# A change to a kernel

A Trainium2 kernel in raw Bass. Each change is traced through the code before it is run; then its result is given, and at the end why.

## The inputs

From the reference program:

~~~python
kernel_name = 'mk_metaformer_d1_conv_nchw768_r4_6ead0f'
~~~

The reference program's inputs, by name, type and shape:

~~~text
x: float32 [8, 192, 16, 16]
L0_conv_Wq: float32 [192, 192]
L0_conv_Wk: float32 [192, 192]
L0_conv_Wv: float32 [192, 192]
L0_conv_Wo_w: float32 [192, 192]
L0_conv_Wo_b: float32 [192]
L0_conv_rel_pos_bias: float32 [12, 225]
L0_conv_rel_coords: int32 [64, 64]
L0_ffn_Ws: float32 [192, 9]
L0_ffn_bs: float32 [9]
L0_ffn_W1: float32 [9, 192, 768]
L0_ffn_b1: float32 [9, 768]
L0_ffn_W2: float32 [9, 768, 192]
L0_ffn_b2: float32 [9, 192]
~~~

## The kernel

This version passes the check below. Parts that the changes do not touch are left out, as marked.

~~~python
from contextlib import ExitStack
import concourse.bass as bass
from concourse import mybir
F32 = mybir.dt.float32
F16 = mybir.dt.float16
I32 = mybir.dt.int32
U32 = mybir.dt.uint32
ALU = mybir.AluOpType
ACT = mybir.ActivationFunctionType
AX = mybir.AxisListType.X
B, C, IMG = 8, 192, 16
WS, NH = 8, 12
HD = C // NH
L = WS * WS
T = 128
# ... lines 16 to 21 left out
TBL = (2 * WS - 1) ** 2
TH = (TBL + 1) // 2
HG = 4
RG = HG * HD
GW = HG * L
HEAD_GROUPS = (0, 2, 1)
NP = NH // 2
PAIRS = [g * HG // 2 + n for g in HEAD_GROUPS for n in range(HG // 2)]
# ... lines 30 to 32 left out
S_SCALE = 1.0 / float(HD) ** 0.5
# ... lines 34 to 48 left out
def packed_transposes(pe, bank, rows, ident16):
    for block in range(4):
        mm = pe.transpose(bank[:, block, :], rows[:, block * 128:(block + 1) * 128], ident16[:, :])
# ... lines 52 to 58 left out
def build(nc, x, Wq, Wk, Wv, Wo_w, Wo_b, rpb, rel, Ws, bs, W1, b1, W2, b2, out):
# ... lines 60 to 62 left out
    b1_rows = nc.dram_tensor("b1_rows", (2, NE, FF), F16, kind="Internal").ap()
    bias_by_head = nc.dram_tensor("bias_by_head", (NH, L, L), F32, kind="Internal").ap()
# ... lines 65 to 128 left out
def attention(nc, g):
# ... lines 130 to 135 left out
    x, Wo_b, rpb, rel, Ws, bs, W1, b1, W2, b2 = (
        g[n] for n in ("x", "Wo_b", "rpb", "rel", "Ws", "bs", "W1", "b1", "W2", "b2"))
    mats = [g["Wq"], g["Wk"], g["Wv"], g["Wo_w"]]
    bias_by_head, b1_rows = g["bias_by_head"], g["b1_rows"]
    VB = 4
    XI = 2
    HOT_E, WATT_E = NE - 6, NE - 2
    SB = 3
    HP = 32
    LG = L // 4
    PR = 2 * HD
    with ExitStack() as ctx:
# ... lines 148 to 160 left out
        sc = sb("sc", [128, SB, NH * L], F32)
# ... lines 162 to 165 left out
        bias = sb("bias", [128, NH * L], F32)
# ... lines 167 to 169 left out
        mask8 = sb("mask8", [128, 2 * HG], F32)
        mask = sb("mask", [128, HG], F32)
        parity = sb("parity", [128, 2], F32)
        tab16 = sb("tab16", [TH, 2, 2, HP], F16)
        minus_row = sb("minus_row", [128, 1], F32)
# ... lines 175 to 179 left out
        mx = sb("mx", [128, 2, NH], F32)
        rden = sb("rden", [128, NH], F32)
# ... lines 182 to 193 left out
        HL = L // 2
        idx = [xhl[:, :, :].rearrange("p t c -> p (t c)")[:, 0:2 * HL * L].bitcast(I32),
            x2_room[:, :, :, :].rearrange("p t b c -> p (t b c)")[:, NT * C - HL * L:NT * C].bitcast(I32)]
        room = xhT[:, :, :, :].rearrange("p t b n -> p (t b n)").bitcast(F32)
        tab = room[0:NH, 0:2 * TH]
# ... lines 199 to 206 left out
        hot = w2flat[0:TH, HOT_E * per_e:HOT_E * per_e + 2 * L * L].rearrange("p (k l m) -> p k l m", k=2, l=L)
        away = sc[:, :, :].rearrange("p s c -> p (s c)").bitcast(F16)[:, 0:2 * HL * L].rearrange(
            "p (i c) -> p i c", i=2)
        bias_rows = pT[:, :, :, :].rearrange("p s n q -> p (s n q)")[:, 0:2 * 8 * L].rearrange(
# ... lines 211 to 221 left out
        idx_loaded = [sem("idx_loaded0"), sem("idx_loaded1")]
        tab_mm = sem("tab_mm")
        small_loaded = sem("small_loaded")
        tab_loaded = sem("tab_loaded")
# ... lines 226 to 233 left out
        consts = sem("consts")
        dve_consts = sem("dve_consts")
        tails_ready = sem("tails_ready")
        wt_mm = sem("wt_mm")
        wt_kept = sem("wt_kept")
        small_hi = sem("small_hi")
# ... lines 240 to 242 left out
        hot_ready = sem("hot_ready")
        bias_mm = sem("bias_mm")
        bias_kept = sem("bias_kept")
        bias_stored = sem("bias_stored")
        away_ready = sem("away_ready")
# ... lines 248 to 298 left out
        PE_PROGRAM = (("weights_to_keys_0", 4), ("x_to_tokens", 0), ("attended_to_channels", 5),
                      ("weights_to_keys_1", 4), ("project_values", 1), ("xh_to_channels", 7),
                      ("output_projection", 5), ("project", 1), ("attend", 4), ("even_scores", 2),
                      ("normed_to_channels", 0), ("logits", 7), ("odd_scores", 2))
        ACT_PROGRAM = (("keep_x", 0), ("keep_attendedT", 5), ("scale_w2", 1), ("keep_values_0", 1), ("cast_w1", 1),
                       ("weightsT_0", 4), ("keep_xhT", 7), ("cast_w2", 1), ("xh_high", XH_LAG), ("keep_queries", 1),
                       ("exponentials", 3), ("keep_normedT", 0), ("scale_w1", 0))
        DVE_PROGRAM = (("add_bias", 3), ("statistics_1", 0), ("row_max", 3), ("keep_values_1", 1), ("weightsT_1", 4),
                       ("xh", XH_LAG), ("normed", 0), ("residual", 5), ("normalise", 4), ("keep_logits", 7),
                       ("head_blocks", 1))
        POOL_PROGRAM = (("softmax_shift", 3), ("split_w1", 2), ("xh_low", 6), ("split_w2", 1))
        STEPS = NT + 1 + max(lag for program in (PE_PROGRAM, ACT_PROGRAM, DVE_PROGRAM, POOL_PROGRAM)
                             for _, lag in program)
        HALVES = 2 * (NE - 1)
        FIRST_SPLIT = 1
        STEPS = max(STEPS, FIRST_SPLIT + HALVES + max(lag for _, lag in POOL_PROGRAM))
        WEIGHT_STAGES = ("scale_w1", "cast_w1", "scale_w2", "cast_w2", "split_w1", "split_w2")
        BIAS_BANKS = (p_s[:, 0:512], p_s[:, 512:1024])
        def values(h):
            return p_v[h * L:(h + 1) * L, 0:C].rearrange("p (w n d) -> p w n d", w=2, n=NP)
        def score_cols(place):
            return slice(place * GW, (place + 1) * GW)
        def stages(step, program, functions):
            by_name = {f.__name__: f for f in functions}
            for name, lag in program:
                if name in WEIGHT_STAGES:
                    half = step - FIRST_SPLIT - lag
                    if 0 <= half < HALVES:
                        by_name[name](half // 2, half % 2)
                elif 0 <= step - lag < NT:
                    by_name[name](step - lag)
        def ahead(stage, t, other):
            names = [name for name, _ in PE_PROGRAM]
# ... lines 332 to 337 stand in the diff
                for half in range(2):
                    sp.dma_start(stage[half * LC:(half + 1) * LC, MIX, :], weights[128:C]).then_inc(loaded, 16)
            def image(b):
                if b >= XI:
                    sp.wait_ge(xT_mm, TPI * (b - XI + 1))
                sp.dma_start(xin[:, b % XI, :, :],
# ... lines 344 to 366 stand in the diff
                sp.dma_start(wsr[place:place + 1, BIAS, :], bs.unsqueeze(0)).then_inc(small_loaded, 16)
            sp.dma_start(b1stage, b1).then_inc(small_loaded, 16)
            for half in range(2):
                sp.dma_start(b2stage[half * ER:half * ER + NE, :], b2).then_inc(small_loaded, 16)
            image(1)
            sp.wait_ge(consts0, 9)
            sp.dma_start(w1s[LC:128, :, BIAS, :], zeros[LC:128, :].unsqueeze(1).to_broadcast([128 - LC, NE, FF])
                         ).then_inc(w1_zeroed, 16)
            def load_main(e):
                if e >= 2:
                    sp.wait_ge(w1_lo, e - 1)
                if e == NE - 1:
                    sp.wait_ge(tail_lo, e)
                sp.dma_start(main_stage(e), W1[e][0:128]).then_inc(main_loaded[e % 2], 16)
            def load_tail(e):
                if e >= 2:
                    sp.wait_ge(tail_lo, e - 1)
                for half in range(2):
                    sp.dma_start(tail_stage(e)[half * LC:(half + 1) * LC, :], W1[e][128:C]
                                 ).then_inc(tail_loaded[e % 2], 16)
            def load_w2(e):
                if e >= 2:
                    sp.wait_ge(w2_lo, 2 * (e - 1))
                if e + 1 >= HOT_E:
                    sp.wait_ge(bias_mm, 1)
                    sp.wait_ge(wt_mm, 4)
                sp.dma_start(w2_stage(e), W2[e].rearrange("(f p) c -> p f c", p=128)).then_inc(w2_loaded[e % 2], 16)
            def copy_tail(e):
                sp.wait_ge(tail_hi, e + 1)
                sp.dma_start(w1s[0:LC, e, BIAS, :], w1s[0:LC, e, MIX, :]
                             ).then_inc(tails_copied if e else first_tail_copied, 16)
            for e in range(2):
# ... lines 399 to 406 stand in the diff
            sp.wait_ge(b1_parked, 16)
            for half in range(2):
                sp.dma_start(w1s[LC + half:LC + half + 1, :, BIAS, :], b1_rows[half:half + 1, :, :]
                             ).then_inc(b1_stored, 16)
            for e in range(2, NE):
                if e + 1 < B:
                    image(e + 1)
                if e < NE - 1:
                    load_main(e)
                    load_w2(e)
                    load_tail(e)
                else:
                    load_w2(e)
                    load_tail(e)
                    load_main(e)
                copy_tail(e - 2)
            copy_tail(NE - 2)
            for i, (a, b) in enumerate(((0, NT - 4), (NT - 4, NT))):
                sp.wait_ge(xh_lo, b)
                sp.wait_ge(tails_ready, 2)
# ... lines 427 to 437 left out
        def gpsimd_part(pool):
# ... lines 439 to 455 left out
            pool.affine_select(out=mask8[:, :], in_=mask8[:, :], compare_op=ALU.is_ge, fill=0.0, base=0,
                               pattern=[[-HD, 2 * HG]], channel_multiplier=1).then_inc(consts0, 1)
            pool.wait_ge(consts0, 14)
            pool.affine_select(out=mask8[:, :], in_=mask8[:, :], compare_op=ALU.is_ge, fill=0.0, base=HD - 1,
                               pattern=[[HD, 2 * HG]], channel_multiplier=-1).then_inc(consts0, 1)
            pool.wait_ge(consts0, 15)
            pool.tensor_tensor(mask[:, :], mask8[:, 0:HG], mask8[:, HG:2 * HG], ALU.add).then_inc(consts0, 1)
            pool.wait_ge(consts0, 16)
            pool.tensor_tensor(parity[:, :], mask[:, 0:2], mask[:, 2:HG], ALU.add).then_inc(consts0, 1)
            pool.iota(minus_row[:, :], [[0, 1]], base=0, channel_multiplier=-1,
# ... lines 466 to 482 left out
            pool.memset(ones16[:, :], 1.0).then_inc(consts, 1)
            def softmax_shift(t):
                pool.wait_ge(s_max, t + 1)
                s = sc[:, t % SB, :].rearrange("p (h m) -> p h m", h=NH)
                pool.tensor_tensor(s, s, mx[:, t % 2, :].unsqueeze(2).to_broadcast([128, NH, L]),
# ... lines 488 to 522 left out
            for step in range(STEPS):
                if step == 4:
                    pool.dma_start(ys[0:NT * T, :].rearrange("(t p) c -> p t c", p=T),
                                   zeros[:, 0:2 * C].bitcast(F32).unsqueeze(1).to_broadcast([128, NT, C])
                                   ).then_inc(ys_zeroed, 16)
                if step < NT + XH_LAG:
                    deviations(step)
                stages(step, POOL_PROGRAM, (softmax_shift, xh_low, split_w1, split_w2))
        def scalar_part(act, tile):
            for i in range(2):
                act.dma_start(idx[i], rel.rearrange("l m -> (l m)")[i * HL * L:(i + 1) * HL * L].unsqueeze(0)
                              .to_broadcast([128, HL * L])).then_inc(idx_loaded[i], 16)
            def keep_weights():
                for m, bank in enumerate((p_qk, p_v, p_t[0], p_t[1])):
                    act.wait_ge(wt_mm, m + 1)
                    by_half = bank[0:CH, 0:2 * C].rearrange("p (k o) -> p k o", k=2)
                    if m == 1:
                        act.activation(wT[:, :, C:C + RG], by_half[:, :, 128:C], ACT.Copy)
                        act.activation(wT[:, :, C + RG:2 * C], by_half[:, :, 0:128], ACT.Copy).then_inc(wt_kept, 1)
                    else:
                        act.activation(wT[:, :, m * C:(m + 1) * C] if m < 3 else woT[0:CH, :, :], by_half, ACT.Copy
# ... lines 544 to 549 stand in the diff
                act.wait_ge(small_loaded, 16 * 10)
# ... lines 551 to 566 stand in the diff
            def keep_normedT(t):
                act.wait_ge(xnT_mm, t + 1)
                if t >= 2:
                    act.wait_ge(qk_mm, t - 1)
                    act.wait_ge(v_mm, t - 1)
                act.activation(xnT[:, t % 2, :, :], p_n[0:CH, 0:2 * T].rearrange("p (k n) -> p k n", k=2),
                               ACT.Copy).then_inc(xnT_ready, 1)
            def keep_queries(t):
                act.wait_ge(qk_mm, t + 1)
                if t >= 2:
# ... lines 577 to 584 stand in the diff
                    act.wait_ge(pv_mm, t - VB + 1)
                if t == 0:
                    act.wait_ge(dve_consts, 11)
                act.activation(v2[0:L, t % VB, :, :, 0, 0:HD], values(0), ACT.Copy).then_inc(v_kept[0], 1)
            def exponentials(t):
                act.wait_ge(s_sub, t + 1)
                act.activation(sc[:, t % SB, :], sc[:, t % SB, :], ACT.Exp).then_inc(p_ready, 1)
            def weightsT_0(t):
                act.wait_ge(pT_mm[0], t + 1)
                if t >= 2:
                    act.wait_ge(pv_mm, t - 1)
                act.activation(pT[:, t % 2, 0:3, :], p_t[0][:, 0:3 * T].rearrange("p (n q) -> p n q", n=3), ACT.Copy
                               ).then_inc(pT_kept[0], 1)
            def keep_attendedT(t):
                act.wait_ge(oT_mm, t + 1)
                if t >= 1:
                    act.wait_ge(wo_mm, t)
                act.activation(oT[0:CH, :, :], p_n[0:CH, 0:2 * T].rearrange("p (k n) -> p k n", k=2),
                               ACT.Copy).then_inc(oT_ready, 1)
            def xh_high(t):
                act.wait_ge(xh_ready, t + 1)
                act.activation(xhl[:, t, C:HW], xhf[:, 128:C], ACT.Copy)
                act.activation(xhl[:, t, 0:C], xhf[:, :], ACT.Copy).then_inc(xh_hi, 1)
            def keep_xhT(t):
# ... lines 609 to 614 left out
                act.activation(xhT[:, t, :, :], p_n[:, 0:2 * T].bitcast(F16).rearrange("p (b n) -> p b n", b=4),
                               ACT.Copy).then_inc(xhT_ready, 1)
            def scale_w1(e, tail):
                if tail:
                    act.wait_ge(tail_loaded[e % 2], 16 * 2 * (e // 2 + 1))
                    act.activation(tail_stage(e), tail_stage(e), ACT.Copy, scale=SF).then_inc(w1_scaled, 1)
                else:
                    act.wait_ge(main_loaded[e % 2], 16 * (e // 2 + 1))
                    if e >= 1:
                        act.wait_ge(w1_lo, e)
                    act.activation(main_stage(e), main_stage(e), ACT.Copy, scale=SF).then_inc(w1_scaled, 1)
            def cast_w1(e, tail):
                act.wait_ge(w1_scaled, 2 * e + tail + 1)
                if tail:
                    act.activation(w1s[:, e, MIX, :], tail_stage(e), ACT.Copy).then_inc(tail_hi, 1)
                else:
                    act.activation(w1s[:, e, HI, :], main_stage(e), ACT.Copy).then_inc(w1_hi, 1)
            def scale_w2(e, half):
                if half == 0:
                    act.wait_ge(w2_loaded[e % 2], 16 * (e // 2 + 1))
                    if e >= 1:
                        act.wait_ge(w2_lo, 2 * e - 1)
                r = slice(half * NF // 2, (half + 1) * NF // 2)
                act.activation(w2_stage(e)[:, r, :], w2_stage(e)[:, r, :], ACT.Copy, scale=SF).then_inc(w2_scaled, 1)
            def cast_w2(e, half):
# ... lines 640 to 650 stand in the diff
                                           keep_attendedT, xh_high, keep_xhT, scale_w1, cast_w1, scale_w2, cast_w2))
                if 0 <= step - DRAIN_STEP < DRAIN:
                    tile(step - DRAIN_STEP)
        def vector_part(dve, tile):
            dve.memset(tab[:, :], 0.0).then_inc(dve_consts, 1)
            dve.memset(wsr[LC:128, BIAS, :], 0.0).then_inc(dve_consts, 1)
            dve.memset(b2stage[:, :], 0.0).then_inc(dve_consts, 1)
            dve.memset(v2[:, 0:2, :, :, :, :], 0.0).then_inc(dve_consts, 1)
            dve.memset(tab16[:, :, :, :], 0.0).then_inc(dve_consts, 1)
            def more_constants():
                dve.memset(v2[:, 2:VB, :, :, :, :], 0.0).then_inc(dve_consts, 1)
                dve.memset(oT[CH:CH + 1, 0, :], 1.0).then_inc(dve_consts, 1)
                dve.wait_ge(dve_consts, 7)
                for h in range(2):
                    for w in range(2):
                        dve.memset(v2[64 * h:64 * h + 64, :, w, :, h, HD], 1.0).then_inc(dve_consts, 1)
            def tails():
                dve.wait_ge(away_ready, 2)
                dve.memset(xhl[:, :, ONE:XW], 0.0).then_inc(tails_ready, 1)
                dve.wait_ge(tails_ready, 1)
                dve.memset(xhl[:, :, ONE:ONE + 2], 1.0).then_inc(tails_ready, 1)
            def table_low():
                dve.wait_ge(small_hi, 1)
                dve.tensor_tensor(tab16[:, :, 1, 0:NH], p_s[0:TH, 0:2 * NH].rearrange("p (k h) -> p k h", k=2),
                                  tab16[:, :, 0, 0:NH], ALU.subtract).then_inc(small_lo, 1)
            def small_weights():
                dve.wait_ge(small_hi, 4)
                dve.wait_ge(consts, 1)
                for lo, src, hi in (
                        (ws16[:, LO, :], wsr[:, HI, :], ws16[:, HI, :]),
                        (ws16[LC:128, MIX, :], wsr[LC:128, MIX, :], ws16[LC:128, MIX, :]),
                        (ws16[LC:LC + 1, BIAS, :], wsr[LC:LC + 1, BIAS, :], ws16[LC:LC + 1, BIAS, :]),
                        (b2s[ER:2 * ER, :], b2stage[ER:2 * ER, :], b2s[ER:2 * ER, :]),
                        (b1hl[:, 1, :], b1stage, b1hl[:, 0, :])):
                    dve.scalar_tensor_tensor(out=lo, in0=src, scalar=SF, in1=hi, op0=ALU.mult,
                                             op1=ALU.subtract).then_inc(small_lo, 1)
                dve.tensor_scalar(pid[ER:2 * ER, :], pid[ER:2 * ER, :], float(-ER), None, ALU.add
                                  ).then_inc(pid_ready, 1)
# ... lines 689 to 700 stand in the diff
                    dve.wait_ge(xnT_mm, t)
                dve.tensor_scalar(blocks(xn[:, :]), x2[:, t], mv[:, t % 2, 0, 0:1], rstd[:, t % 2, 0:1],
                                  ALU.subtract, ALU.mult).then_inc(xn_ready, 1)
            def statistics_1(t):
                dve.wait_ge(x_kept, t + 1)
                dve.bn_stats(stat[:, 0, t % 2, :], x2[:, t]).then_inc(stat1, 1)
                dve.wait_ge(stat1, t + 1)
                dve.bn_aggr(mv[:, t % 2, 0, :], stat[:, 0, t % 2, :]).then_inc(mv1, 1)
            def head_blocks(t):
                dve.wait_ge(qk_mm, t + 1)
                dve.wait_ge(q_kept, t + 1)
                if t >= 2:
                    dve.wait_ge(s_mm, t - 1)
                for dst, keys in ((ka, p_qk[:, 2 * T:3 * T]), (kc, p_qk[RG:2 * RG, T:2 * T])):
                    rows = 128 if dst is ka else RG
                    shape = [rows, 2, 2, L]
                    blk = dve.tensor_tensor(
                        dst[:, t % 2, :, :, :],
                        keys.rearrange("p (w m) -> p w m", w=2).unsqueeze(2).to_broadcast(shape),
                        parity[128 - rows:128, :].unsqueeze(1).unsqueeze(3).to_broadcast(shape), ALU.mult)
                blk.then_inc(kbd_ready, 1)
            def keep_values_1(t):
                dve.wait_ge(v_mm, t + 1)
                if t == 0:
                    dve.wait_ge(dve_consts, 11)
# ... lines 726 to 728 left out
            def add_bias(t):
# ... lines 730 to 735 left out
                dve.scalar_tensor_tensor(out=sc[:, t % SB, :], in0=p_s[:, 0:NH * L], scalar=S_SCALE,
                                         in1=bias[:, :], op0=ALU.mult, op1=ALU.add).then_inc(s_biased, 1)
            def row_max(t):
# ... lines 739 to 741 left out
                dve.tensor_reduce(mx[:, t % 2, :], sc[:, t % SB, :].rearrange("p (h m) -> p h m", h=NH), AX, ALU.max
# ... lines 743 to 749 left out
            def normalise(t):
                dve.wait_ge(pv_mm, t + 1)
                heads = p_v[:, 0:NH * VW].rearrange("p (h d) -> p h d", h=NH)
                if t >= 1:
                    dve.wait_ge(o_norm, t)
                dve.reciprocal(rden[:, :], heads[:, :, HD]).then_inc(rden_ready, 1)
                dve.wait_ge(rden_ready, t + 1)
                if t >= 1:
                    dve.wait_ge(oT_mm, t)
                dve.tensor_tensor(on[:, :].rearrange("p (h d) -> p h d", h=NH), heads[:, :, 0:HD],
                                  rden[:, :].unsqueeze(2).to_broadcast([128, NH, HD]), ALU.mult).then_inc(o_norm, 1)
            def residual(t):
                dve.wait_ge(wo_mm, t + 1)
                dve.scalar_tensor_tensor(out=x2[:, t], in0=blocks(p_x[:, 0:C]), scalar=1.0, in1=x2[:, t],
                                         op0=ALU.mult, op1=ALU.add).then_inc(x2_ready, 1)
                dve.wait_ge(x2_ready, t + 1)
                dve.bn_stats(stat[:, 1, t % 2, :], x2[:, t]).then_inc(stat2, 1)
                dve.wait_ge(stat2, t + 1)
                dve.bn_aggr(mv[:, t % 2, 1, :], stat[:, 1, t % 2, :]).then_inc(mv2, 1)
            def xh(t):
                dve.wait_ge(rstd_ready, t + XH_LAG + 1)
                if t >= 1:
                    dve.wait_ge(xh_hi, t)
                    dve.wait_ge(xh_lo, t)
                dve.tensor_scalar(blocks(xhf[:, :]), x2[:, t], mv[:, t % 2, 1, 0:1], rstd[:, t % 2, 1:2],
                                  ALU.subtract, ALU.mult).then_inc(xh_ready, 1)
# ... lines 776 to 785 stand in the diff
                    small_weights()
                stages(step, DVE_PROGRAM, (statistics_1, normed, head_blocks, keep_values_1, add_bias, row_max,
                                           weightsT_1, normalise, residual, xh, keep_logits))
                if 0 <= step - DRAIN_STEP < DRAIN:
                    tile(step - DRAIN_STEP)
        def tensor_part(pe, tile):
            pe.wait_ge(consts, 1)
            def transpose_weights():
                pe.wait_ge(watt_loaded, 16 * 4)
                for m, bank in enumerate((p_qk, p_v, p_t[0], p_t[1])):
                    for k in range(2):
                        for r in range(2):
# ... lines 798 to 803 stand in the diff
                                      ident[0:NH, 0:NH])
                mm.then_inc(tab_mm, 1)
# ... lines 806 to 812 stand in the diff
                            for j in range(4):
                                first = j * LG + b * LG // 2
                                mm = pe.matmul(bank[HP * j:HP * (j + 1), :], tab16[:, k, a, :],
                                               hot[:, k, first:first + LG // 2, :].rearrange("p l m -> p (l m)"),
                                               start=(k == 0 and a == 0), stop=(k == 1 and a == 1))
                mm.then_inc(bias_mm, 1)
            def bank_read(stage, t, readers):
                for other, read, per_tile in readers:
                    n = ahead(stage, t, other)
                    if n >= 1:
                        pe.wait_ge(read, per_tile * n)
            def x_to_tokens(t):
                b = t // TPI
                pe.wait_ge(x_loaded[b % XI], 16 * (b // XI + 1))
                bank_read("x_to_tokens", t, P_X_READ)
                for k in range(2):
                    cols = xin[:, b % XI, k, (t % TPI) * T:(t % TPI + 1) * T]
                    mm = pe.transpose(p_x[:, k * CH:(k + 1) * CH], cols, ident[0:CH, 0:CH])
                mm.then_inc(xT_mm, 1)
            def normed_to_channels(t):
                pe.wait_ge(xn_ready, t + 1)
                bank_read("normed_to_channels", t, P_N_READ)
                for k in range(2):
                    mm = pe.transpose(to_windows(p_n[0:CH, k * T:(k + 1) * T]), xn[:, k * CH:(k + 1) * CH],
                                      ident[:, :])
                mm.then_inc(xnT_mm, 1)
            def project(t):
                pe.wait_ge(xnT_ready, t + 1)
                if t == 0:
                    pe.wait_ge(wt_kept, 4)
                if t >= 1:
                    pe.wait_ge(q_kept, t)
                    pe.wait_ge(kbd_ready, t)
                for c in range(3):
                    for k in range(2):
# ... lines 848 to 855 stand in the diff
                    pe.wait_ge(wt_kept, 4)
                bank_read("project_values", t, P_V_READ)
                by_parity = wT[:, :, 2 * C:3 * C].rearrange("p k (n h d) -> p k h n d", n=NP, h=2)
                for w in range(2):
                    for k in range(2):
                        for h in range(2):
                            mm = pe.matmul(p_v[h * L:(h + 1) * L, w * CH:(w + 1) * CH],
                                           xnT[:, t % 2, k, w * L:(w + 1) * L], by_parity[:, k, h, :, :],
                                           start=(k == 0), stop=(k == 1))
                mm.then_inc(v_mm, 1)
            def score_pairs(t, odd, done):
                for row, chunk, keys, place in ((0, 0, ka, 0), (RG, 0, ka, 2), (0, 1, kc, 1)):
                    r = slice(row + odd * PR, row + odd * PR + PR)
                    first = place * GW + odd * 2 * L
                    for w in range(2):
                        mm = pe.matmul(p_s[w * L:(w + 1) * L, first:first + 2 * L],
                                       q[r, t % 2, chunk, w * L:(w + 1) * L], keys[r, t % 2, w, :, :],
                                       start=True, stop=True, tile_position=(r.start, w * L))
                mm.then_inc(done, 1)
            def warm(matmuls):
                for _ in range(matmuls):
                    pe.matmul(p_t[1][:, :], ident16[:, :],
# ... lines 878 to 884 stand in the diff
                    pe.wait_ge(bias_kept, 2)
                else:
                    pe.wait_ge(s_biased, t)
                score_pairs(t, 0, s_even)
            def odd_scores(t):
                pe.wait_ge(s_even, t + 1)
                score_pairs(t, 1, s_mm)
            def weights_to_keys(t, h):
                pe.wait_ge(p_ready, t + 1)
                if t >= 1:
                    pe.wait_ge(pT_kept[h], t)
                for n in range(3):
                    pair = 3 * h + n
                    mm = pe.transpose(p_t[h][:, n * T:(n + 1) * T],
                                      sc[:, t % SB, pair * 2 * L:(pair + 1) * 2 * L], ident[:, :])
                mm.then_inc(pT_mm[h], 1)
            def weights_to_keys_0(t):
                weights_to_keys(t, 0)
            def weights_to_keys_1(t):
                weights_to_keys(t, 1)
            def attend(t):
# ... lines 906 to 909 left out
                for n, pair in enumerate(PAIRS):
# ... lines 911 to 915 left out
                if t < 2:
                    warm(2)
# ... lines 918 to 928 left out
                    mm = pe.matmul(p_x[:, 0:C], oT[0:CH + 1 - k, k, :], woT[0:CH + 1 - k, k, :],
                                   start=(k == 0), stop=(k == 1))
                mm.then_inc(wo_mm, 1)
            def xh_to_channels(t):
                pe.wait_ge(xh_lo, t + 1)
                bank_read("xh_to_channels", t, P_N_READ)
                if t == 0:
                    pe.wait_ge(tails_ready, 2)
                bank = p_n[:, 0:2 * T].bitcast(F16).rearrange("p (b n) -> p b n", b=4)
                packed_transposes(pe, bank, xhl[:, t, :], ident16).then_inc(xhT_mm, 1)
            def logits(t):
                pe.wait_ge(xhT_ready, t + 1)
                bank_read("logits", t, P_X_READ)
                if t == 0:
                    pe.wait_ge(small_lo, 6)
                for n, (w, b, rows) in enumerate(PACKED):
                    mm = pe.matmul(p_x[:, 0:NE], xhT[0:rows, t, b, :], ws16[0:rows, w, :], start=(n == 0),
                                   stop=(n == len(PACKED) - 1))
                mm.then_inc(lg_mm, 1)
            P_X_READ = (("x_to_tokens", x_kept, 1), ("output_projection", x2_ready, 1), ("logits", lg_kept, 1))
# ... lines 949 to 957 stand in the diff
                if 0 <= step - DRAIN_STEP < DRAIN:
                    tile(step - DRAIN_STEP)
        return dict(sync=sync_part, gpsimd=gpsimd_part, scalar=scalar_part, vector=vector_part, tensor=tensor_part,
                    p_x=p_x, p_n=p_n, p_qk=p_qk, p_v=p_v, p_s=p_s, p_t=p_t, xhT_ready=xhT_ready, lg_kept=lg_kept,
                    w1_hi=w1_hi, w1_lo=w1_lo, tail_lo=tail_lo, w2_hi=w2_hi, w2_lo=w2_lo,
                    first_tail_copied=first_tail_copied, tails_copied=tails_copied, tail_loaded=tail_loaded, b1_stored=b1_stored, ohc_ready=ohc_ready,
                    s_biased=s_biased, pT_kept=pT_kept, o_norm=o_norm, q_kept=q_kept, kbd_ready=kbd_ready,
                    main_loaded=main_loaded, w2_loaded=w2_loaded, xh_lo=xh_lo, small_lo=small_lo, consts=consts,
                    rows_stored=rows_stored, ys_zeroed=ys_zeroed)
def experts(nc, g, front):
    (ident, ident16, ones16, w1s, w2s,  x2, xhl, xhT, lg, tri, ltm, eio, kio, jio, pmax, omp, etile, xs,
     ys, out) = (
        g[n] for n in ("ident", "ident16", "ones16", "w1s", "w2s", "x2", "xhl", "xhT",
                       "lg", "tri", "ltm", "eio", "kio", "jio", "pmax", "omp", "etile", "xs", "ys", "out"))
    ohc = g["ohc"]
    b2s, pid, w1stage, w2stage, xt = (g[n] for n in ("b2s", "pid", "w1stage", "w2stage", "xt"))
    lane, token1, spare, source, target = (g[n] for n in ("lane", "token1", "spare", "source", "target"))
    HF = NF // 2
    YB, RB, FB = 4, 7, 4
    AHEAD = 7
# ... lines 978 to 996 left out
    with ExitStack() as ctx:
# ... lines 998 to 1122 left out
        def scalar_part(act):
# ... lines 1124 to 1134 left out
            def keep_result(t):
                b = t // TPI
                act.wait_ge(fin_mm, t + 1)
                act.activation(outc[:, b, :, (t % TPI) * T:(t % TPI + 1) * T],
                               p_f[t % 2][0:CH, 0:2 * T].rearrange("p (k n) -> p k n", k=2), ACT.Copy
                               ).then_inc(fin_kept, 1)
            def keep_tokens(j):
# ... lines 1142 to 1144 left out
                act.activation(tokT[:, j % YB, :, :], rows_bank, ACT.Copy).then_inc(tok_kept, 1)
# ... lines 1146 to 1161 left out
        def vector_part(dve):
# ... lines 1163 to 1172 left out
            def choose_experts():
# ... lines 1174 to 1177 left out
                link(dve.tensor_scalar(cand[:, :, :], lg[:, :, :], 0.0, float(NE), ALU.is_lt, ALU.mult))
                link(dve.tensor_tensor(cand[:, :, :], cand[:, :, :], over_tiles(eio[:, :]), ALU.add))
                link(dve.tensor_reduce(expert, cand[:, :, :], AX, ALU.min))
                dve.tensor_tensor(oh[:, :, :], over_tiles(eio[:, :]), by_expert(expert), ALU.is_equal
# ... lines 1182 to 1194 left out
            def own_lanes():
# ... lines 1196 to 1201 left out
                dve.scalar_tensor_tensor(out=own_lane, in0=full, scalar=-float(T), in1=rank, op0=ALU.mult, op1=ALU.add
# ... lines 1203 to 1225 left out
            def mark_lanes(half):
# ... lines 1227 to 1230 left out
                dve.tensor_tensor(at_lane[:, tiles, :], lane[:, :].unsqueeze(1).to_broadcast(wide),
                                  own_lane[:, tiles].unsqueeze(2).to_broadcast(wide), ALU.is_equal
                                  ).then_inc(at_lane_ready, 1)
            def first_tiles():
# ... lines 1235 to 1243 left out
                link(dve.memset(first[:, 0:1], float(NR)))
# ... lines 1245 to 1248 left out
            def carry_tokens():
                table = [128, NT, NR]
                link(dve.tensor_tensor(in_tile[:, :, :], jio[:, :].unsqueeze(1).to_broadcast(table),
                                       own_tile.unsqueeze(2).to_broadcast(table), ALU.is_equal))
                dve.tensor_tensor(carried[:, :, :], in_tile[:, :, :], token1[:, :].unsqueeze(2).to_broadcast(table),
                                  ALU.mult).then_inc(carried_ready, 1)
            def token_numbers():
# ... lines 1256 to 1258 left out
                link(dve.scalar_tensor_tensor(out=padding[:, :], in0=found, scalar=0.0, in1=spare[:, :],
                                              op0=ALU.is_equal, op1=ALU.mult))
                dve.scalar_tensor_tensor(out=target[:, :], in0=found, scalar=-1.0, in1=padding[:, :],
                                         op0=ALU.add, op1=ALU.add).then_inc(target_ready, 1)
            def tile_experts():
# ... lines 1264 to 1268 left out
                link(dve.tensor_scalar(ejf[:, 1, :], ejf[:, 0, :], 1.0, float(NE - 1), ALU.add, ALU.min))
                link(dve.tensor_copy(etile[:, :], ejf[0:1, 1, :]))
                dve.tensor_scalar(ohe[:, :], ejf[:, 1, :], pid[:, 0:1], None, ALU.is_equal).then_inc(ohe_ready, 1)
# ... lines 1272 to 1365 left out
        def tensor_part(pe):
            def hidden(n):
# ... lines 1368 to 1391 left out
                for f in range(NF):
                    for m, (a, b, rows) in enumerate(PACKED):
# ... lines 1394 to 1398 left out
            def outputs(n):
# ... lines 1400 to 1417 left out
                for f in range(NF):
                    if f % HF == 0:
                        pe.wait_ge(h_lo[f // HF], n + 1)
                    for m, (a, b) in enumerate(PASSES):
# ... lines 1422 to 1479 left out
def kernel(**inputs):
# ... lines 1481 to 1490 left out
    for i, (shape, dtype) in enumerate(_OUTS):
# ... lines 1492 to 1497 left out
~~~

## The check

Each version is built for the chip and then run in the instruction-level simulator with its race detector on. The run must end, and the outputs must be finite and agree with the reference within bounds. A version can fail by a data race, a semaphore race, a deadlock, NaN or inf, wrong values, a read of memory that it has not written, or a refusal by the build. The simulator fills memory that was never written with NaN and refuses most reads of bytes that still belong to an earlier tile.

## Change 1, to the kernel above

~~~diff
--- before.py
+++ after.py
@@ -332,6 +332,10 @@
             lags = dict(PE_PROGRAM)
             n = t + lags[stage] - lags[other] + (names.index(other) < names.index(stage))
             return max(0, min(n, NT))
+        def store_bias(queue, j):
+            queue.dma_start(bias_by_head[:, j * LG:(j + 1) * LG, :].rearrange("h l m -> h (l m)"),
+                            bias_rows[HP * j:HP * j + NH, :, :].rearrange("h b c -> h (b c)")
+                            ).then_inc(bias_stored, 16)
         def sync_part(sp):
             def packed(stage, weights, loaded):
                 sp.dma_start(stage[:, HI, :], weights[0:128]).then_inc(loaded, 16)
@@ -344,23 +348,22 @@
                              x[b].rearrange("(k c) i j -> c k (i j)", k=2)).then_inc(x_loaded[b % XI], 16)
             def bias_to_queries():
                 sp.wait_ge(bias_kept, 2)
-                for j in range(4):
-                    sp.dma_start(bias_by_head[:, j * LG:(j + 1) * LG, :].rearrange("h l m -> h (l m)"),
-                                 bias_rows[HP * j:HP * j + NH, :, :].rearrange("h b c -> h (b c)")
-                                 ).then_inc(bias_stored, 16)
+                for j in range(2):
+                    store_bias(sp, j)
                 sp.wait_ge(bias_stored, 16 * 4)
                 for w in range(2):
                     sp.dma_start(bias[w * L:(w + 1) * L, :].rearrange("l (h m) -> l h m", h=NH),
                                  bias_by_head.rearrange("h l m -> l h m")).then_inc(bias_ready, 16)
             image(0)
+            sp.wait_ge(dve_consts, 1)
+            for place, g in enumerate(HEAD_GROUPS):
+                sp.dma_start(tab[place * HG:(place + 1) * HG, 0:TBL], rpb[g * HG:(g + 1) * HG, :]
+                             ).then_inc(tab_loaded, 16)
             for m in range(4):
                 sp.dma_start(watt[:, m, :, :],
                              mats[m].rearrange("(r o) c -> o r c", r=2)).then_inc(watt_loaded, 16)
             sp.dma_start(woT[CH:CH + 1, 0, :], Wo_b.unsqueeze(0)).then_inc(small_loaded, 16)
             sp.wait_ge(dve_consts, 3)
-            for place, g in enumerate(HEAD_GROUPS):
-                sp.dma_start(tab[place * HG:(place + 1) * HG, 0:TBL], rpb[g * HG:(g + 1) * HG, :]
-                             ).then_inc(tab_loaded, 16)
             packed(wsr, Ws, small_loaded)
             sp.dma_start(wsr[0:LC, BIAS, :], Ws[128:C]).then_inc(small_loaded, 16)
             for place in (LC, LC + 1):
@@ -399,8 +402,8 @@
                 load_main(e)
                 load_w2(e)
                 load_tail(e)
+            bias_to_queries()
             image(2)
-            bias_to_queries()
             sp.wait_ge(small_lo, 6)
             sp.wait_ge(w1_zeroed, 16)
             sp.dma_start(b1_rows.rearrange("a e f -> e a f"), b1hl).then_inc(b1_parked, 16)
@@ -544,6 +547,7 @@
                                        ).then_inc(wt_kept, 1)
             def keep_table():
                 act.wait_ge(tab_mm, 1)
+                act.wait_ge(dve_consts, 5)
                 act.activation(tab16[:, :, 0, 0:NH], p_s[0:TH, 0:2 * NH].rearrange("p (k h) -> p k h", k=2), ACT.Copy
                                ).then_inc(small_hi, 1)
             def small_weights():
@@ -551,16 +555,15 @@
                 act.activation(ws16[:, HI:BIAS + 1, :], wsr[:, :, :], ACT.Copy, scale=SF).then_inc(small_hi, 1)
                 act.activation(b2s[:, :], b2stage[:, :], ACT.Copy, scale=SF).then_inc(small_hi, 1)
                 act.activation(b1hl[:, 0, :], b1stage, ACT.Copy, scale=SF).then_inc(small_hi, 1)
-            def away_from_row():
-                act.wait_ge(consts, 1)
-                for i in range(2):
-                    act.wait_ge(idx_loaded[i], 16)
-                    act.activation(away[:, i, :], idx[i], ACT.Identity, bias=minus_row[:, 0:1]
-                                   ).then_inc(away_ready, 1)
+            def away_from_row(i):
+                act.wait_ge(idx_loaded[i], 16)
+                act.activation(away[:, i, :], idx[i], ACT.Identity, bias=minus_row[:, 0:1]).then_inc(away_ready, 1)
             def keep_bias():
                 act.wait_ge(bias_mm, 1)
-                for b, bank in enumerate(BIAS_BANKS):
-                    act.activation(bias_rows[:, b, :], bank, ACT.Copy).then_inc(bias_kept, 1)
+                act.activation(bias_rows[:, 0, :], BIAS_BANKS[0], ACT.Copy).then_inc(bias_kept, 1)
+                act.wait_ge(bias_kept, 2)
+                for j in range(2, 4):
+                    store_bias(act, j)
             def keep_x(t):
                 act.wait_ge(xT_mm, t + 1)
                 act.activation(x2[:, t], blocks(p_x[:, 0:C]), ACT.Copy).then_inc(x_kept, 1)
@@ -577,8 +580,6 @@
                     act.wait_ge(s_mm, t - 1)
                 act.activation(q[:, t % 2, :, :], p_qk[:, 0:2 * T].rearrange("p (c n) -> p c n", c=2), ACT.Copy
                                ).then_inc(q_kept, 1)
-                if t == 0:
-                    keep_bias()
             def keep_values_0(t):
                 act.wait_ge(v_mm, t + 1)
                 if t >= VB:
@@ -640,11 +641,16 @@
                 act.wait_ge(w2_scaled, 2 * e + half + 1)
                 r = slice(half * NF // 2, (half + 1) * NF // 2)
                 act.activation(w2s[:, e, 0, r, :], w2_stage(e)[:, r, :], ACT.Copy).then_inc(w2_hi, 1)
-            away_from_row()
-            for step in range(STEPS):
-                if step == 1:
-                    keep_weights()
-                    keep_table()
+            act.wait_ge(consts, 1)
+            act.activation(rden[:, 0:1], minus_row[:, 0:1], ACT.Identity, bias=minus_row[:, 0:1])
+            away_from_row(0)
+            keep_x(0)
+            keep_table()
+            away_from_row(1)
+            keep_weights()
+            keep_normedT(0)
+            keep_bias()
+            for step in range(1, STEPS):
                 if step == 3:
                     small_weights()
                 stages(step, ACT_PROGRAM, (keep_x, keep_normedT, keep_queries, keep_values_0, exponentials, weightsT_0,
@@ -689,12 +695,14 @@
                 dve.wait_ge(pid_ready, 1)
                 dve.tensor_scalar(ohc[:, :], pid[:, 0:1].to_broadcast([128, T]), 0.0, None, ALU.is_equal
                                   ).then_inc(ohc_ready, 1)
-            def one_hots():
-                for i in range(2):
-                    dve.wait_ge(away_ready, i + 1)
-                    for k in range(2):
-                        dve.tensor_scalar(hot[:, k, i * HL:(i + 1) * HL, :].rearrange("p l m -> p (l m)"),
-                                          away[0:TH, i, :], float(k * TH), None, ALU.is_equal).then_inc(hot_ready, 1)
+            def one_hots(i):
+                dve.wait_ge(away_ready, i + 1)
+                for k in range(2):
+                    dve.tensor_scalar(hot[:, k, i * HL:(i + 1) * HL, :].rearrange("p l m -> p (l m)"),
+                                      away[0:TH, i, :], float(k * TH), None, ALU.is_equal).then_inc(hot_ready, 1)
+            def keep_bias():
+                dve.wait_ge(bias_mm, 1)
+                dve.tensor_copy(bias_rows[:, 1, :], BIAS_BANKS[1]).then_inc(bias_kept, 1)
             def normed(t):
                 dve.wait_ge(rstd_ready, t + 1)
                 if t >= 1:
@@ -776,10 +784,14 @@
             def keep_logits(t):
                 dve.wait_ge(lg_mm, t + 1)
                 dve.tensor_scalar(lg[:, t, :], p_x[:, 0:NE], 1.0 / SF, None, ALU.mult).then_inc(lg_kept, 1)
-            one_hots()
-            for step in range(STEPS):
+            one_hots(0)
+            statistics_1(0)
+            table_low()
+            one_hots(1)
+            normed(0)
+            keep_bias()
+            for step in range(1, STEPS):
                 if step == 1:
-                    table_low()
                     more_constants()
                     tails()
                 if step == 3:
@@ -798,6 +810,7 @@
                             mm = pe.transpose(bank[0:CH, k * C + r * CH:k * C + (r + 1) * CH],
                                               watt[:, m, r, k * CH:(k + 1) * CH], ident[0:CH, 0:CH])
                     mm.then_inc(wt_mm, 1)
+            def transpose_table():
                 pe.wait_ge(tab_loaded, 16 * 3)
                 for k in range(2):
                     mm = pe.transpose(p_s[0:TH, k * NH:(k + 1) * NH], tab[:, k * TH:(k + 1) * TH],
@@ -806,7 +819,6 @@
             def position_bias():
                 pe.wait_ge(hot_ready, 4)
                 pe.wait_ge(small_lo, 1)
-                pe.wait_ge(wt_kept, 4)
                 for b, bank in enumerate(BIAS_BANKS):
                     for k in range(2):
                         for a in range(2):
@@ -848,8 +860,6 @@
                         mm = pe.matmul(p_qk[:, c * T:(c + 1) * T], wT[:, k, c * 128:(c + 1) * 128], xnT[:, t % 2, k, :],
                                        start=(k == 0), stop=(k == 1))
                 mm.then_inc(qk_mm, 1)
-                if t == 0:
-                    position_bias()
             def project_values(t):
                 pe.wait_ge(xnT_ready, t + 1)
                 if t == 0:
@@ -878,7 +888,7 @@
                               ones16[:, :].unsqueeze(1).to_broadcast([128, 4, 128]), start=True, stop=True)
             def even_scores(t):
                 if t == 1:
-                    warm(12)
+                    warm(6)
                 pe.wait_ge(q_kept, t + 1)
                 pe.wait_ge(kbd_ready, t + 1)
                 if t == 0:
@@ -949,9 +959,14 @@
             P_N_READ = (("normed_to_channels", xnT_ready, 1), ("attended_to_channels", oT_ready, 1),
                         ("xh_to_channels", xhT_ready, 1))
             P_V_READ = (("project_values", v_kept[0], 1), ("project_values", v_kept[1], 1), ("attend", o_norm, 1))
-            for step in range(STEPS):
-                if step == 1:
-                    transpose_weights()
+            warm(8)
+            x_to_tokens(0)
+            transpose_table()
+            warm(10)
+            transpose_weights()
+            normed_to_channels(0)
+            position_bias()
+            for step in range(1, STEPS):
                 stages(step, PE_PROGRAM, (x_to_tokens, normed_to_channels, project, project_values, even_scores, odd_scores,
                                           weights_to_keys_0, weights_to_keys_1, attend, attended_to_channels,
                                           output_projection, xh_to_channels, logits))
~~~

### Trace

1. Hunks in order.
   - `store_bias(queue, j)` is new: a DMA from `bias_rows` to `bias_by_head`, `bias_stored` +16.
   - SP stores only j = 0, 1. The `tab` loads move ahead of `watt`, behind `dve_consts >= 1`.
   - `bias_to_queries()` moves ahead of `image(2)`.
   - `keep_table` gains `dve_consts >= 5`.
   - `away_from_row` takes i. ACT's `keep_bias` copies bank 0 only, then stores j = 2, 3.
   - `keep_queries` loses its `keep_bias` call.
   - ACT gets a preamble with a write of `rden[:, 0:1]`. The loop starts at step 1.
   - DVE gets `one_hots(i)`, a `keep_bias` for bank 1, and a preamble.
   - PE gets a separate `transpose_table`, and `position_bias` loses `wt_kept >= 4` and moves. `warm(12)` becomes `warm(6)`, with new `warm(8)` and `warm(10)`.

2. Does the loop from step 1 lose or repeat a stage? At step 0 only lag-0 stages ran. PE has `x_to_tokens`, `normed_to_channels`; ACT has `keep_x`, `keep_normedT`; DVE has `statistics_1`, `normed`. Each preamble calls exactly these for tile 0. `scale_w1` has lag 0, but half = 0 - 1 - 0 = -1 at step 0, so nothing ran. Pool still starts at step 0, so `deviations(0)` is kept. The value of DRAIN_STEP is left out.

3. Is `tab` ready when rpb is loaded? DVE's first memset is `dve.memset(tab[:, :], 0.0).then_inc(dve_consts, 1)`, and only DVE raises this semaphore in printed code. Value 1 therefore means that memset. The later `wsr`, `b2stage`, `v2` and `tab16` memsets may now run beside the DMA. They came after the `tab` memset in the passing version, and overlap with the used table would have needed them to finish first; `wsr` and `b2stage` placements are left out. The `packed(wsr, ...)` load still follows `dve_consts >= 3`.

4. `tab16`: memsets count tab 1, wsr 2, b2stage 3, v2 4, tab16 5. `act.wait_ge(dve_consts, 5)` orders the ACT write behind the zero fill. `table_low` waits `small_hi >= 1`, and `position_bias` waits `small_lo >= 1`. Both halves and the zero columns are in place before PE reads.

5. Bank 0 of `p_s`: PE writes the table transpose, ACT reads after `tab_mm`, and DVE reads after `small_hi >= 1`, so the two readers do not meet. PE overwrites after `small_lo >= 1`, which follows the DVE read. Between these, PE writes only `p_t[1]`, `p_qk`, `p_v`, `p_t[0]` and `p_n`. No conflict in this bank.

6. Which protection goes with the removed `wt_kept >= 4`? `position_bias` writes only `p_s` and reads `tab16` and `hot`, none of which `keep_weights` touches. The banks that `keep_weights` reads are next written by `project(0)` and `project_values(0)`, which still have `pe.wait_ge(wt_kept, 4)`. `p_t` is next written by `warm(6)` at step 3, after that wait. Closed.

7. New warm matmuls write all 512 columns of `p_t[1]` from `ident16` and `ones16`. PE starts with `pe.wait_ge(consts, 1)`, raised by the `ones16` memset. `transpose_weights` then writes `p_t[1]` on the same engine, and the Trainium skill's TensorE page says matmuls start and end in program order. ACT reads that bank only at `wt_mm >= 4`, after all warm matmuls of the preamble. The next warm call is the one of step 6.

8. Split bias copy: ACT reads `BIAS_BANKS[0]`, columns 0:512, and DVE reads columns 512:1024, a different 2 KiB bank. Both wait `bias_mm >= 1`. A float32 VectorE copy out of PSUM is legal. Each adds 1 to `bias_kept`; every printed wait is for 2, the total, in SP, in ACT and in `even_scores(0)`. No partial value can satisfy a wait in either order of arrival.

9. `bias_stored`: SP adds 32 and ACT adds 32, total 64. The one printed wait is `16 * 4`, also the total, so interleaved DMA increments cannot mislead it. The slices j = 0, 1 and j = 2, 3 are disjoint in DRAM. ACT is an allowed HWDGE issuer, and the views are those SP used without a cast.

10. Can `pT` be overwritten while the ACT-issued DMA still reads `bias_rows`? `weightsT_0(0)` needs `pT_mm`, then `p_ready`, `s_sub`, `s_biased`. The first `add_bias` needs `bias`, whose load follows `bias_stored >= 64`; its wait on `bias_ready` is in lines left out and untouched. That total includes the ACT stores, so the chain covers them.

11. `idx[1]` lies over the last HL*L = 2048 words of NT*C = 3072, starting at word 1024. Does `keep_x(0)`, now ahead of `away_from_row(1)`, hit it? Tile 0 lies below word 1024, and tile 5 is the first to meet it. `keep_x(1)` and later follow `away_from_row(1)` on ACT with `keep_bias` between, whose wait on `bias_mm` follows `hot_ready` 4 and so DVE's wait for `away_ready` 2. `idx[0]` lies in `xhl`; `tails` waits `away_ready >= 2`. The parts of `away` in `sc` are read by `one_hots` before DVE's own `add_bias(0)`, and between them DVE's `keep_bias` waits on `bias_mm`, which follows `hot_ready` 4.

12. Unsignalled write `rden[:, 0:1]`: it reads `minus_row` after `consts >= 1`, as `away_from_row` did. DVE's first `reciprocal` to `rden` comes after waits on later ACT increments such as `away_ready` and `p_ready`. The FIFO engine orders the earlier write, just as the first `wT` activation in `keep_weights` relies on its neighbour's increment. The value is finite and is overwritten before `rden` is read.

13. Deadlock walk.
    - SP issues `image(0)`, then `tab`, `watt`, small loads and `image(1)` without any PE result.
    - PE: `x_to_tokens(0)` needs `x_loaded[0] >= 16`; `bank_read` gives n <= 0 for tile 0. `transpose_table` needs 48, `transpose_weights` 64.
    - ACT: `away_from_row(0)`, `keep_x(0)` after `xT_mm` 1, `keep_table` after `tab_mm`, `away_from_row(1)`, `keep_weights`, `keep_normedT(0)`, `keep_bias`.
    - DVE: `one_hots(0)`, `statistics_1(0)`, `table_low` after `small_hi`, `one_hots(1)`, `normed(0)` after Pool's deviations, then `keep_bias`.
    - PE gets `xn_ready` 1, then `hot_ready` 4 and `small_lo` 1, so `bias_mm` fires. DVE's `keep_bias` then lets ACT's `bias_kept >= 2` pass.
    No wait points back.

14. SP's `bias_to_queries()` now delays `image(2)`. Its waits need only the preambles and its own two stores. `x_to_tokens(2)` and `(3)` use image 1, loaded earlier. If `load_w2(1)` meets HOT_E, it waits `bias_mm` and `wt_mm`, both produced without later SP work. `image(2)` keeps `xT_mm >= 2`.

15. Middle and last trips: for t >= 1 all stages are as before, and step 1 on DVE still runs `more_constants` and `tails`, taking `dve_consts` to 11. `warm(6)` changes time only. The arithmetic of the bias is unchanged.

16. Weighing: no fault follows from the printed lines. The riskiest new access is the two-engine copy and two-queue store of `bias_rows`, closed by `act.wait_ge(bias_kept, 2)` and `sp.wait_ge(bias_stored, 16 * 4)`. The residual doubt is in left-out buffer placements around `tab`. The forecast is a pass.

Verdict before the run: it passes the check (chance of passing: 86 in 100).

### Result

The version passed the check.

## Why change 1 passed

A near version failed with a data race:

~~~text
RaceCondition: Single-core race (core 0)
WRITE(tab16) without proper synchronization with prior op WRITE(tab16) which is DVE instruction #5, but this WRITE is only synchronized with DVE instructions through #1.
Prior Instruction I-1805 : DVE Memset out=[dt.uint32@tab16_set:[[64, 113], [1, 64]]] mode=Const constant=0  update:S[dve_consts]++1
Current Instruction I-828 : ACT Activation wait:S[tab_mm]>=1 out=[dt.float16@tab16_set:[[128, 113], [64, 2], [1, 12]]] in=[dt.float32@p_s_set:[[1024, 113], [1, 24]], 0, 1, 0] func=ActivationFunctionType.Copy  update:S[small_hi]++1
~~~

From that version to this one:

~~~diff
--- before.py
+++ after.py
@@ -548,4 +548,5 @@
             def keep_table():
                 act.wait_ge(tab_mm, 1)
+                act.wait_ge(dve_consts, 5)
                 act.activation(tab16[:, :, 0, 0:NH], p_s[0:TH, 0:2 * NH].rearrange("p (k h) -> p k h", k=2), ACT.Copy
                                ).then_inc(small_hi, 1)
~~~

The place that broke in the near version was ACT's first write to `tab16`, now early in the new preamble. DVE zero-fills all of `tab16` in its fifth memset, and ACT then writes heads over part of it. `act.wait_ge(dve_consts, 5)` orders the two: only the five opening memsets can bring the count to 5, because DVE raises it in queue order.

The near version differs only by that line. Its message names I-828, the ACT copy, and I-1805, the DVE memset, and says ACT was synchronized with DVE only through #1. That matches the moved `tab` load. `tab_mm` now follows `tab_loaded`, whose DMAs follow `sp.wait_ge(dve_consts, 1)`, which covers only the `tab` memset.

In the passing kernel `keep_table` ran at step 1, after `keep_normedT(0)`. That stage waits on `xnT_mm`, PE waited on `xn_ready`, and DVE's `normed(0)` stands behind all five memsets. The old load wait of 3 alone would not have covered #5. The preamble puts `keep_table()` before `keep_normedT(0)`, so this indirect cover is gone. The rule, that two engines' writes to the same bytes need an ordering, comes from the message. The Trainium skill's overview page agrees that unsynchronized concurrent access is a real hazard.

On a chip. No chip run of this version is shown, and a pass in the simulator leaves that open.

The trace in hindsight. The forecast was right. Step 4 decided it: it counted `tab16` as the fifth memset and closed the write with the new wait, though it did not say that `keep_normedT(0)` had given the cover before.

Step 3 is loose in "The later `wsr`, `b2stage`, `v2` and `tab16` memsets may now run beside the DMA": all four may, but not all are new. The old wait was `dve_consts >= 3`, so `v2` (4) and `tab16` (5) already could; only `wsr` (2) and `b2stage` (3) are new.

Step 16 names the "two-engine copy and two-queue store of `bias_rows`" as riskiest, a judgement that no run shown tests; it leaves out the `tab16` write, where the near run failed.

Steps 3, 10, 12 and 14 rested partly on left-out lines. The pass settles, for the simulator, the `tab` placement doubt and the unsignalled `rden` write.

To carry over. When a stage is hoisted ahead of others on its engine, list the waits in the stages it jumps over and check that its own waits still reach every earlier writer of its output. Where a producer's wait count is lowered too, recount how far each consumer is ordered through it.
